# A change to a kernel

A Trainium2 kernel in raw Bass. Each change is traced through the code before it is run; then its result is given, and at the end why.

## The inputs

From the reference program:

~~~python
kernel_name = 'mk_adj_ffn_d1_adj_r2_e4d03a'
~~~

The reference program's inputs, by name, type and shape:

~~~text
x: float32 [16, 512, 256]
adj: float32 [16, 512, 512]
L0_gnn_W1: float32 [512, 256]
L0_gnn_b1: float32 [512]
L0_gnn_gamma: float32 [512]
L0_gnn_beta: float32 [512]
L0_gnn_W2: float32 [256, 512]
L0_gnn_b2: float32 [256]
L0_ffn_weight: float32 [256, 256]
~~~

## The kernel

This version passes the check below. Parts that the changes do not touch are left out, as marked.

~~~python
import concourse.bass as bass
from concourse import mybir
from concourse.alu_op_type import AluOpType as ALU
from contextlib import ExitStack
def adjacency_gnn_then_fp8_ffn(nc, x, adj, W1, b1, gamma, beta, W2, b2, ffn_w, out):
    FP32, FP16, BF16, U32 = mybir.dt.float32, mybir.dt.float16, mybir.dt.bfloat16, mybir.dt.uint32
    ACT = mybir.ActivationFunctionType
    AX = mybir.AxisListType
    ALL_REDUCE_MAX = bass.bass_isa.ReduceOp.max
    PART = 128
    G, C, D = x.shape
    F = W1.shape[0]
    TILES = C // PART
    DT = D // PART
    FT = F // PART
    assert (TILES, DT, FT) == (4, 2, 4) and G % 2 == 0 and G >= 6 and W2.shape == (D, F) and ffn_w.shape == (D, D)
    PAIRS = TILES // 2
    EPS = 1e-5
    FP8_MAX = 448.0
    AMAX_FLOOR = 1e-12
    SMALLEST = 1.2e-38
    M_SCALE = 64.0
    Z_DOWN = 1.0 / 16.0
    Z_SCALE = M_SCALE * Z_DOWN
    W_SCALE = 256.0
    X_DOWN = 1.0 / 16.0
    X_SCALE = W_SCALE * X_DOWN
    EXPONENT = 0x7F800000
    WEIGHT_FLOOR = 1e-30
    ROUND_FLOOR = 1.5 * 2.0 ** -6
    ROUND_SCALE = float(2 ** 20 - 1)
    W_PAD = 4
    U_STRIDE = D + 2
    x_dram = x.rearrange("g (p k) d -> g p k d", k=TILES)
    adj_dram = adj.rearrange("g (p k) e -> g p k e", k=TILES)
    out_dram = out.rearrange("g (p k) d -> g p k d", k=TILES)
    edge_w_dram = adj[:, 0, :]
    with ExitStack() as ctx:
        def sb(name, shape, dt):
            return ctx.enter_context(nc.sbuf_tensor(name, shape, dt))
        rows = sb("rows", [PART, 240], FP32)
        taken = [0]
        def small(*shape):
            size = 1
            for s in shape:
                size *= s
            at, taken[0] = taken[0], taken[0] + size
            part = rows[:, at:at + size]
            return part if len(shape) == 1 else part.rearrange("p (a b) -> p a b", b=shape[1])
        def sem(name):
            return ctx.enter_context(nc.semaphore(name))
        x1 = sb("x1", [PART, G, TILES, D], FP32)
# ... lines 53 to 55 left out
        w2_hi = sb("w2_hi", [PART, FT, D], FP16)
        w2_lo = sb("w2_lo", [PART, FT, D], FP16)
# ... lines 58 to 61 left out
        beta_col = sb("beta_col", [PART, FT], FP32)
        ident = sb("ident", [PART, PART], FP32)
# ... lines 64 to 69 left out
        adj_in = sb("adj_in", [PART, TILES, C], FP32)
        H = [sb(f"H{p}", [PART, TILES, C], FP16) for p in range(2)]
        HT = [sb(f"HT{p}", [PART, TILES, C], FP16) for p in range(2)]
        u = sb("u", [PART, TILES, D], FP32)
        u_hi = sb("u_hi", [PART, TILES, U_STRIDE], FP16)
        u_lo = sb("u_lo", [PART, TILES, D], FP16)
        m_hi = sb("m_hi", [PART, TILES, D], FP16)
        m_lo = sb("m_lo", [PART, TILES, D], FP16)
# ... lines 78 to 94 left out
        count64 = small(TILES)
        binv64 = small(TILES)
# ... lines 97 to 117 left out
        w_amax = small(4)
# ... lines 119 to 122 left out
        w_mul = small(4)
        dinv_mul = small(2)
        bias_mul = small(1)
        bias_col = small(DT)
# ... lines 127 to 131 left out
        w2T_raw = setup[:, 3072:4096].rearrange("p (k d) -> p k d", k=FT)
        w2g_raw = setup[:, 4096:5120].rearrange("p (k d) -> p k d", k=FT)
        edge_rows = setup[:, 5120:5632]
# ... lines 135 to 140 left out
        ffn_raw = setup[:, 7168:7680]
# ... lines 142 to 145 left out
        q_nat = [HT[p][:, 0:2, :].rearrange("p a b -> p (a b)").bitcast(BF16) for p in range(2)]
        qT = [HT[p][:, 2:4, :].bitcast(BF16) for p in range(2)]
        bank = [ctx.enter_context(nc.psum_tensor(f"bank{i}", [PART, 512], FP32)) for i in range(8)]
        p_banks = [bank[0], bank[1], bank[2], bank[0]]
        p2_banks = [bank[1], bank[2], bank[0], bank[1]]
        o_banks = [bank[2], bank[0], bank[1], bank[2]]
        t_banks = [bank[3], bank[4], bank[5], bank[3]]
# ... lines 153 to 159 left out
        x_in, adj_fetched = sem("x_in"), sem("adj_fetched")
        w1_in, w2_in, ffn_in, edge_in, vec_in = sem("w1_in"), sem("w2_in"), sem("ffn_in"), sem("edge_in"), sem("vec_in")
        ident_zero, ident_done, consts_done, ident16_done = sem("ident_zero"), sem("ident_done"), sem("consts_done"), sem("ident16_done")
        edge_rows_zero, edge_rows_T, setup_vec = sem("edge_rows_zero"), sem("edge_rows_T"), sem("setup_vec")
        w1_T, w2_T, bias_T = sem("w1_T"), sem("w2_T"), sem("bias_T")
        w1T_copied, w2T_copied = sem("w1T_copied"), sem("w2T_copied")
        amax_rows, amax_all, scales_done = sem("amax_rows"), sem("amax_all"), sem("scales_done")
        w2g_done, bias_col_psum, bias_col_done, bias_out = sem("w2g_done"), sem("bias_col_psum"), sem("bias_col_done"), sem("bias_out")
        w1_hi_done, w2_hi_done, weights_done, edge_w_done, bias_done = (
            sem("w1_hi_done"), sem("w2_hi_done"), sem("weights_done"), sem("edge_w_done"), sem("bias_done"))
# ... lines 170 to 174 left out
        H_done, HT_psum, HT_done, edge_w_copied = sem("H_done"), sem("HT_psum"), sem("HT_done"), sem("edge_w_copied")
        p_psum, binv_done, m_hi_done, m_lo_done = sem("p_psum"), sem("binv_done"), sem("m_hi_done"), sem("m_lo_done")
        z_psum, z_hi_done, z_lo_done = sem("z_psum"), sem("z_hi_done"), sem("z_lo_done")
        d_psum, dve_chain = sem("d_psum"), sem("dve_chain")
# ... lines 179 to 191 left out
        def wait(eng, semaphore, count):
            if isinstance(count, int) and count <= 0:
                return
            eng.wait_ge(semaphore, count)
        def run_steps(eng, step):
            for n in range(3):
                step(n, n % 2, n)
            with eng.Fori(3, G - 2, 2) as n:
                step(n, 1, None)
                step(n + 1, 0, None)
            for n in range(G - 1, G + 2):
                step(n, n % 2, n)
        def run_ffn_steps(eng, step):
            for n in range(2):
                step(n, n % 2, n)
            with eng.Fori(2, G - 3, 2) as n:
                step(n, 0, None)
                step(n + 1, 1, None)
            for n in range(G - 2, G + 2):
                step(n, n % 2, n)
        def first_order(at):
            if at == 1:
                return ((True, (0, 1, 2, 3)), (False, (0, 1, 2, 3)))
            return ((True, (0, 1, 2)), (False, (0, 1, 2)), (True, (3,)), (False, (3,)))
        def live(at, g_ahead):
            return at is None or 0 <= at + g_ahead < G
        @block.sync
        def _(sp):
            sp.dma_start(x1[:, 0, :, :], x_dram[0]).then_inc(x_in, 16)
            sp.dma_start(adj_in[:, :, :], adj_dram[0]).then_inc(adj_fetched, 16)
            sp.dma_start(w1_raw, W1.rearrange("(k p) d -> p k d", p=PART)).then_inc(w1_in, 16)
            sp.dma_start(w2_raw, W2.rearrange("(k p) f -> p k f", p=PART)).then_inc(w2_in, 16)
            sp.dma_start(ffn_raw.rearrange("p (k d) -> p k d", k=DT), ffn_w.rearrange("(k p) d -> p k d", p=PART)).then_inc(ffn_in, 16)
            def fetch(g):
                wait(sp, x_in, 16 * g)
                sp.dma_start(x1[:, bass.ds(g, 1), :, :], x_dram[bass.ds(g, 1)].rearrange("g p k d -> p g k d")).then_inc(x_in, 16)
                wait(sp, H_done, g)
                sp.dma_start(adj_in[:, :, :], adj_dram[bass.ds(g, 1)].rearrange("g p k e -> p (g k) e")).then_inc(adj_fetched, 16)
            with sp.Fori(1, G) as g:
                fetch(g)
            with sp.Fori(0, G) as g:
                sp.wait_ge(y_done, (g + 1) * PAIRS)
                sp.dma_start(out_dram[bass.ds(g, 1)].rearrange("g p k d -> p g k d"), x1[:, bass.ds(g, 1), :, :]).then_inc(out_stored, 16)
            sp.wait_ge(out_stored, 16 * G)
        @block.gpsimd
        def _(pool):
# ... lines 238 to 247 left out
            def x_inverse_std(g):
                pool.wait_ge(x_moments, g + 1)
                nc.gpsimd.tensor_tensor(x_var[:, :], x_mv[:, :, 1], eps_col[:, :], ALU.add).then_inc(x_var_done, 1)
                pool.wait_ge(x_var_done, g + 1)
                nc.gpsimd.tensor_tensor(x_rstd[:, :], x_var[:, :], minus_half[:, :], ALU.pow).then_inc(x_rstd_done, 1)
            def u_low(g):
                pool.wait_ge(u_hi_done, g + 1)
                wait(pool, p_psum, TILES * g)
                nc.gpsimd.tensor_tensor(u_lo[:, :, :], u[:, :, :], u_hi[:, :, 0:D], ALU.subtract).then_inc(u_lo_done, 1)
            def make_base(g):
                nc.gpsimd.tensor_tensor(u[:, :, :], u[:, :, :], b2_all[:, :].unsqueeze(1).to_broadcast([PART, TILES, D]), ALU.add).then_inc(base_half, 1)
                pool.wait_ge(base_half, g + 1)
                nc.gpsimd.tensor_tensor(pool_gate[:, :], eps_col[:, :], eps_col[:, :], ALU.add)
                base = x1[:, bass.ds(g, 1), :, :].rearrange("p g k d -> p (g k) d")
                nc.gpsimd.tensor_tensor(base, base, u[:, :, :], ALU.add).then_inc(base_done, 1)
            def fetch_edge_w(g):
                wait(pool, d_psum, g)
                nc.gpsimd.tensor_copy(edge_w_now[:, :, :], edge_w[:, :, bass.ds(g, 1), :].rearrange("p k g c -> p (k g) c")).then_inc(edge_w_copied, 1)
            def normalise_h(g):
                pool.wait_ge(sq_done, TILES * (g + 1))
                nc.gpsimd.tensor_tensor(h_var[:, :], h_sq[:, :], one_by_f[:, :], ALU.mult).then_inc(h_var_done, 1)
                pool.wait_ge(h_var_done, 2 * g + 1)
                nc.gpsimd.tensor_tensor(h_var[:, :], h_var[:, :], eps_col[:, :], ALU.add).then_inc(h_var_done, 1)
                pool.wait_ge(h_var_done, 2 * g + 2)
                nc.gpsimd.tensor_tensor(h_rstd[:, :], h_var[:, :], minus_half[:, :], ALU.pow).then_inc(h_rstd_done, 1)
                pool.wait_ge(h_rstd_done, g + 1)
                nc.gpsimd.tensor_tensor(h_shift[:, :], h_neg_mean[:, :], h_rstd[:, :], ALU.mult).then_inc(h_shift_done, 1)
                pool.wait_ge(h_shift_done, g + 1)
                nc.gpsimd.tensor_tensor(pool_gate[:, :], eps_col[:, :], eps_col[:, :], ALU.add)
                for t in (2, 3):
                    nc.gpsimd.tensor_scalar(h[:, t, :], h[:, t, :], h_rstd[:, t:t + 1], h_shift[:, t:t + 1], ALU.mult, ALU.add).then_inc(h_done_pool, 1)
            def v_inverse_std(g):
                pool.wait_ge(v_moments, g + 1)
                nc.gpsimd.tensor_tensor(v_var[:, :], v_mv[:, :, 1], eps_col[:, :], ALU.add).then_inc(v_var_done, 1)
                nc.gpsimd.tensor_scalar(v_neg_mean[:, :], v_mv[:, :, 0], -1.0, 0.0, ALU.mult, ALU.add).then_inc(v_var_done, 1)
                pool.wait_ge(v_var_done, 2 * (g + 1))
                nc.gpsimd.tensor_tensor(v_rstd[:, :], v_var[:, :], minus_half[:, :], ALU.pow).then_inc(v_rstd_done, 1)
                pool.wait_ge(v_rstd_done, g + 1)
                nc.gpsimd.tensor_tensor(v_shift[:, :], v_neg_mean[:, :], v_rstd[:, :], ALU.mult).then_inc(v_shift_done, 1)
# ... lines 287 to 295 left out
            def step(n, par, at):
# ... lines 297 to 303 left out
                if at == 0:
                    pool.wait_ge(w2T_copied, PAIRS)
                    nc.gpsimd.tensor_tensor(w2g_raw, w2T_raw, gamma_col[:, :].unsqueeze(2).to_broadcast([PART, FT, D]),
                                            ALU.mult).then_inc(w2g_done, 1)
                if live(at, 0):
                    normalise_h(n)
                if at == 0:
                    pool.wait_ge(amax_rows, 4)
                    nc.gpsimd.partition_all_reduce(w_amax_all[:, 1:4], w_amax[:, 1:4], PART, ALL_REDUCE_MAX).then_inc(amax_all, 1)
                    make_base(1)
                if live(at, -1):
                    v_inverse_std(n - 1)
            run_steps(pool, step)
            pool.wait_ge(row_amax_done, 1)
            nc.gpsimd.partition_all_reduce(ffn_scale[:, 1:2], ffn_scale[:, 0:1], PART, ALL_REDUCE_MAX).then_inc(all_amax_done, 1)
            def ffn_step(n, par, at):
                if live(at, 0):
                    pool.wait_ge(q_sum_done, n + 1)
                    wait(pool, qT_psum, n - 1)
                    nc.gpsimd.tensor_tensor(q_nat[par], q_sum[par], q_rounder[par], ALU.subtract).then_inc(q_done, 1)
            run_ffn_steps(pool, ffn_step)
        @block.scalar
        def _(act):
# ... lines 327 to 333 left out
            def u_high(g):
                act.wait_ge(u_done, TILES * (g + 1))
                wait(act, p_psum, TILES * g)
                nc.scalar.activation(u_hi[:, :, 0:D], u[:, :, :], ACT.Copy).then_inc(u_hi_done, 1)
# ... lines 338 to 341 left out
            def step(n, par, at):
                for is_m, tiles in first_order(at):
                    for j in tiles:
                        if is_m and live(at, 0):
                            act.wait_ge(binv_done, TILES * n + j + 1)
                            nc.scalar.activation(m_hi[:, j, :], p_banks[j][:, 0:D], ACT.Copy, scale=binv64[:, j:j + 1]).then_inc(m_hi_done, 1)
                        if not is_m and live(at, -1):
                            act.wait_ge(hT_psum, TILES * (n - 1) + j + 1)
                            nc.scalar.activation(hT_hi[:, j, :], t_banks[j][:, :], ACT.Copy).then_inc(hT_hi_done, 1)
                if at == 0:
                    act.wait_ge(scales_done, 1)
                    for k in range(DT):
                        nc.scalar.activation(w1_hi[:, k, :], w1T_raw[:, k, :], ACT.Copy, scale=w_mul[:, 0:1]).then_inc(w1_hi_done, 1)
                if at == 1:
                    act.wait_ge(scales_done, 2)
                    nc.scalar.activation(w2_hi[:, :, :], w2g_raw, ACT.Copy, scale=w_mul[:, 1:2]).then_inc(w2_hi_done, 1)
                if live(at, 0):
                    for k in range(DT):
                        act.wait_ge(z_psum, DT * n + k + 1)
                        nc.scalar.activation(z_hi[:, k, :], z_banks[k][:, :], ACT.Copy, scale=Z_DOWN).then_inc(z_hi_done, 1)
                if at == 0:
                    for q in range(PAIRS):
# ... lines 364 to 382 left out
                for is_m, t in ((True, 0), (True, 1), (False, 0), (True, 2), (False, 1), (True, 3), (False, 2), (False, 3)):
                    if (is_m, t) == (False, 0) and live(at, 0):
                        act.wait_ge(mean_done, n + 1)
                    if is_m and live(at, -1):
                        act.wait_ge(p2_psum, TILES * (n - 1) + t + 1)
                        nc.scalar.activation(m_hi[:, t, :], p2_banks[t][:, 0:D], ACT.Copy, scale=binv[1 - par][:, t:t + 1]).then_inc(m2_hi_done, 1)
                    if not is_m and live(at, 0):
                        nc.scalar.activation(squares[t], h[:, t, :], ACT.Square, bias=h_neg_mean[:, t:t + 1],
                                             accum_out=h_sq[:, t:t + 1]).then_inc(sq_done, 1)
                if live(at, 0):
                    act.wait_ge(h_shift_done, n + 1)
                    for t in range(2):
                        nc.scalar.activation(h[:, t, :], h[:, t, :], ACT.Identity,
                                             bias=h_shift[:, t:t + 1], scale=h_rstd[:, t:t + 1]).then_inc(h_done, 1)
            run_steps(act, step)
            act.wait_ge(ffn_scales_done, 1)
            def magnitude(g, par, first):
                if not first:
                    act.wait_ge(q_rounder_done, g - 1)
                nc.scalar.activation(q_abs[par], v[:, bass.ds(g, 1), :, :].rearrange("p g k d -> p (g k d)"), ACT.Abs,
                                     scale=ffn_scale[:, 4:5]).then_inc(q_abs_done, 1)
            magnitude(0, 0, True)
            magnitude(1, 1, True)
            def ffn_step(n, par, at):
                if live(at, 2):
                    magnitude(n + 2, par, False)
                if live(at, 0):
                    act.wait_ge(qT_psum, n + 1)
                    wait(act, y_psum, PAIRS * (n - 1))
                    nc.scalar.activation(qT[par], qT_banks[par][:, :].bitcast(BF16).rearrange("p (k c) -> p k c", k=DT),
                                         ACT.Copy).then_inc(qT_done, 1)
            run_ffn_steps(act, ffn_step)
        @block.vector
        def _(dve):
            chain = [0]
            def link(ins, k=1):
                chain[0] += k
                ins.then_inc(setup_vec, 1)
                dve.wait_ge(setup_vec, chain[0])
# ... lines 422 to 427 left out
            def x_statistics(g):
                dve.wait_ge(x_in, 16 * (g + 1))
                nc.vector.memset(dve_gate[:, 0:1], 0.0)
                for t in range(TILES):
                    nc.vector.bn_stats(x_six[:, t, :], x1[:, bass.ds(g, 1), t, :].rearrange("p g d -> p (g d)")).then_inc(x_six_done, 1)
                dve.wait_ge(x_six_done, TILES * (g + 1))
                nc.vector.memset(dve_gate[:, 1:2], 0.0)
                for t in range(TILES):
                    ins = nc.vector.bn_aggr(x_mv[:, t, :], x_six[:, t, :])
                ins.then_inc(x_moments, 1)
            def make_u(g):
                dve.wait_ge(x_rstd_done, g + 1)
                wait(dve, base_done, g)
                for t in range(TILES):
                    nc.vector.tensor_scalar(u[:, t, :], x1[:, bass.ds(g, 1), t, :].rearrange("p g d -> p (g d)"),
                                            x_mv[:, t, 0:1], x_rstd[:, t:t + 1], ALU.subtract, ALU.mult).then_inc(u_done, 1)
            def make_mask(g, par):
                dve.wait_ge(adj_fetched, 16 * (g + 1))
                nc.vector.tensor_scalar(H[par][:, :, :], adj_in[:, :, :], 0.0, None, ALU.not_equal).then_inc(H_done, 1)
            x_statistics(0)
            make_u(0)
            make_mask(0, 0)
            dve.wait_ge(edge_rows_T, 1)
            edge_psum = bank[7][:, :].rearrange("p (k c) -> p k c", k=TILES)[:, :, 0:G]
            link(nc.vector.tensor_copy(edge_cols, edge_psum))
            nc.vector.tensor_copy(edge_w[:, :, :, 0], edge_cols).then_inc(edge_w_done, 1)
            dve.wait_ge(edge_w_done, 1)
            link(nc.vector.tensor_tensor(edge_rest, edge_cols, edge_w[:, :, :, 0], ALU.subtract))
            nc.vector.tensor_copy(edge_w[:, :, :, 1], edge_rest).then_inc(edge_w_done, 1)
            dve.wait_ge(edge_w_done, 2)
            link(nc.vector.tensor_tensor(edge_rest2, edge_rest, edge_w[:, :, :, 1], ALU.subtract))
            nc.vector.tensor_copy(edge_w[:, :, :, 2], edge_rest2).then_inc(edge_w_done, 1)
            dve.wait_ge(w1_in, 16)
            nc.vector.tensor_reduce(w_amax[:, 0:1], w1_raw, AX.XY, ALU.max, apply_absolute_value=True).then_inc(amax_rows, 1)
            x_statistics(1)
            def scale_w1():
                dve.wait_ge(amax_all, 1)
                link(nc.vector.tensor_scalar(w_safe[:, 0:1], w_amax_all[:, 0:1], WEIGHT_FLOOR, None, ALU.max))
                link(nc.vector.tensor_scalar(w_pow2[:, 0:1].bitcast(U32), w_safe[:, 0:1].bitcast(U32), EXPONENT, None, ALU.bitwise_and))
                link(nc.vector.reciprocal(w_inv[:, 0:1], w_pow2[:, 0:1]))
                nc.vector.tensor_scalar(w_mul[:, 0:1], w_inv[:, 0:1], W_SCALE, None, ALU.mult).then_inc(scales_done, 1)
                link(nc.vector.tensor_scalar(dinv_mul[:, 0:1], w_pow2[:, 0:1], 1.0 / (Z_SCALE * W_SCALE), None, ALU.mult))
            def magnitudes():
                dve.wait_ge(w2g_done, 1)
                nc.vector.tensor_reduce(w_amax[:, 1:2], w2g_raw, AX.XY, ALU.max, apply_absolute_value=True).then_inc(amax_rows, 1)
                dve.wait_ge(ffn_in, 16)
                nc.vector.tensor_reduce(w_amax[:, 3:4], ffn_raw, AX.X, ALU.max, apply_absolute_value=True).then_inc(amax_rows, 1)
                link(nc.vector.tensor_reduce(w_amax[:, 2:3], bias_col[:, :], AX.X, ALU.max, apply_absolute_value=True))
                nc.vector.tensor_scalar(w_amax[:, 2:3], w_amax[:, 2:3], 1.0 / F, None, ALU.mult).then_inc(amax_rows, 1)
            def scale_w2():
                dve.wait_ge(amax_all, 2)
                link(nc.vector.tensor_tensor(w_safe[:, 1:2], w_amax_all[:, 1:2], w_amax_all[:, 2:3], ALU.max))
                link(nc.vector.tensor_scalar(w_safe[:, 1:2], w_safe[:, 1:2], WEIGHT_FLOOR, None, ALU.max))
                link(nc.vector.tensor_scalar(w_pow2[:, 1:2].bitcast(U32), w_safe[:, 1:2].bitcast(U32), EXPONENT, None, ALU.bitwise_and))
                link(nc.vector.reciprocal(w_inv[:, 1:2], w_pow2[:, 1:2]))
                nc.vector.tensor_scalar(w_mul[:, 1:2], w_inv[:, 1:2], W_SCALE, None, ALU.mult).then_inc(scales_done, 1)
                nc.vector.tensor_scalar(bias_mul[:, :], w_inv[:, 1:2], X_SCALE, None, ALU.mult)
                link(nc.vector.tensor_scalar(dinv_mul[:, 1:2], w_pow2[:, 1:2], 1.0 / X_SCALE, None, ALU.mult))
                nc.vector.tensor_scalar(dinv2[0][:, :], dinv[:, :], dinv_mul[:, 1:2], None, ALU.mult).then_inc(dinv2_done, 1)
                link(nc.vector.tensor_scalar(bias_f, bias_f, bias_mul[:, :], None, ALU.mult))
                link(nc.vector.tensor_copy(bias_hi_f, bias_f))
                link(nc.vector.tensor_tensor(bias_lo_f, bias_f, bias_hi_f, ALU.subtract))
                for q in range(PAIRS):
                    nc.vector.tensor_copy(bias_row[0:1, q, :], bias_hi_f[0:1, :]).then_inc(bias_done, 1)
                    nc.vector.tensor_copy(bias_row[32:33, q, :], bias_lo_f[32:33, :]).then_inc(bias_done, 1)
            def round_ffn_weight():
                link(nc.vector.tensor_scalar(w_safe[:, 3:4], w_amax_all[:, 3:4], AMAX_FLOOR, None, ALU.max))
                link(nc.vector.reciprocal(w_inv[:, 3:4], w_safe[:, 3:4]))
                link(nc.vector.tensor_scalar(w_mul[:, 3:4], w_inv[:, 3:4], FP8_MAX, None, ALU.mult))
                link(nc.vector.reciprocal(ffn_scale[:, 6:7], w_mul[:, 3:4]))
                link(nc.vector.tensor_scalar(wq_in, ffn_raw, w_mul[:, 3:4], None, ALU.mult))
                link(nc.vector.scalar_tensor_tensor(wq_rounder, wq_in, -1.0, wq_in, ALU.mult, ALU.max))
                link(nc.vector.tensor_scalar(wq_rounder, wq_rounder, ROUND_FLOOR, ROUND_SCALE, ALU.max, ALU.mult))
                link(nc.vector.tensor_tensor(wq_sum, wq_in, wq_rounder, ALU.add))
                link(nc.vector.tensor_tensor(wq[:, :, :].rearrange("p k d -> p (k d)"), wq_sum, wq_rounder, ALU.subtract))
            def step(n, par, at):
                def maskT_out(j):
                    dve.wait_ge(HT_psum, 2 * n + j + 1)
                    nc.vector.tensor_copy(HT[par][:, 2 * j:2 * j + 2, :].rearrange("p a c -> p (a c)"),
                                          ht_banks[j][:, :].bitcast(FP16)).then_inc(HT_done, 1)
                def m_low(j):
                    dve.wait_ge(m_hi_done, TILES * n + j + 1)
                    nc.vector.scalar_tensor_tensor(m_lo[:, j, :], p_banks[j][:, 0:D], binv64[:, j:j + 1], m_hi[:, j, :],
                                                   ALU.mult, ALU.subtract).then_inc(m_lo_done, 1)
                def h_low(t):
                    dve.wait_ge(hT_hi_done, TILES * (n - 1) + t + 1)
                    nc.vector.tensor_tensor(hT_lo[:, t, :], t_banks[t][:, :], hT_hi[:, t, :], ALU.subtract).then_inc(hT_lo_done, 1)
                def invert_count(j):
                    dve.wait_ge(p_psum, TILES * n + j + 1)
                    nc.vector.tensor_scalar(count64[:, j:j + 1], p_banks[j][:, D:D + 1], 1.0, 1.0 / M_SCALE, ALU.max, ALU.mult).then_inc(dve_chain, 1)
                    dve.wait_ge(dve_chain, 5 * n + j + 1)
                    nc.vector.reciprocal(binv64[:, j:j + 1], count64[:, j:j + 1]).then_inc(binv_done, 1)
                m_before_h = ((maskT_out, 0), (invert_count, 0), (invert_count, 1), (m_low, 0), (invert_count, 2), (m_low, 1), (m_low, 2))
                h_before_m = ((h_low, 0), (h_low, 1))
                m_last = ((invert_count, 3), (maskT_out, 1), (m_low, 3))
                h_last = ((h_low, 2), (h_low, 3))
                order = m_before_h + m_last + h_before_m + h_last if at == 1 else m_before_h + h_before_m + m_last + h_last
                for work, j in order:
                    if at == 1 and (work, j) == (h_low, 0):
                        scale_w2()
                    if live(at, -1 if work is h_low else 0):
                        work(j)
                if at == 0:
                    scale_w1()
                if at == 1:
                    dve.wait_ge(w2_hi_done, 1)
                    nc.vector.scalar_tensor_tensor(w2_lo[:, :, :], w2g_raw, w_mul[:, 1:2], w2_hi[:, :, :],
                                                   ALU.mult, ALU.subtract).then_inc(weights_done, 1)
                if at == G:
                    round_ffn_weight()
                if live(at, 0):
# ... lines 539 to 544 left out
                    for t in range(TILES):
                        ins = nc.vector.bn_aggr(v_mv[:, t, :], v_six[:, t, :])
                    ins.then_inc(v_moments, 1)
                if live(at, 1) and at != 0:
                    x_statistics(n + 1)
                if at == 0:
                    for k in range(DT):
                        dve.wait_ge(w1_hi_done, k + 1)
                        nc.vector.scalar_tensor_tensor(w1_lo[:, k, :], w1T_raw[:, k, :], w_mul[:, 0:1], w1_hi[:, k, :],
                                                       ALU.mult, ALU.subtract).then_inc(weights_done, 1)
                if live(at, 0):
                    for k in range(DT):
                        dve.wait_ge(z_hi_done, DT * n + k + 1)
                        nc.vector.scalar_tensor_tensor(z_lo[:, k, :], z_banks[k][:, :], Z_DOWN, z_hi[:, k, :],
                                                       ALU.mult, ALU.subtract).then_inc(z_lo_done, 1)
                if live(at, 1):
                    make_u(n + 1)
                if live(at, 0):
                    dve.wait_ge(d_psum, n + 1)
                    nc.vector.tensor_reduce(deg[:, :], d_bank[:, 0:TILES * W_PAD].rearrange("p (k c) -> p k c", c=W_PAD), AX.X, ALU.add).then_inc(deg_steps, 1)
                    dve.wait_ge(deg_steps, 4 * n + 1)
                    nc.vector.tensor_scalar(deg_pos[:, :], deg[:, :], 0.0, None, ALU.is_gt)
# ... lines 567 to 584 left out
                if live(at, 0):
                    dve.wait_ge(dinv1_done, n + 1)
                    if at == 0:
                        dve.wait_ge(vec_in, 64)
                    for t in range(TILES):
                        if at == 0 and t == 2:
                            dve.wait_ge(bias_col_psum, 1)
                            nc.vector.tensor_copy(bias_col[:, :], bank[0][:, 0:DT]).then_inc(bias_col_done, 1)
                        dve.wait_ge(a_psum, TILES * n + t + 1)
                        nc.vector.scalar_tensor_tensor(h[:, t, :], a_banks[t][:, :], dinv1[:, t:t + 1], b1_all[:, :],
                                                       ALU.mult, ALU.add).then_inc(a_done, 1)
                    dve.wait_ge(relu_done, TILES * (n + 1))
                    nc.vector.tensor_scalar(h_neg_mean[:, :], h_sum[:, :], -1.0 / F, None, ALU.mult).then_inc(mean_done, 1)
                if live(at, -1):
                    for t in range(TILES):
                        dve.wait_ge(m2_hi_done, TILES * (n - 1) + t + 1)
                        nc.vector.scalar_tensor_tensor(m_lo[:, t, :], p2_banks[t][:, 0:D], binv[1 - par][:, t:t + 1], m_hi[:, t, :],
                                                       ALU.mult, ALU.subtract).then_inc(m2_lo_done, 1)
                if live(at, 1):
                    make_mask(n + 1, 1 - par)
                if at == 0:
                    dve.wait_ge(bias_T, 1)
                    nc.vector.tensor_copy(bias_f, bank[0][:, D:2 * D]).then_inc(bias_out, 1)
                    magnitudes()
                if live(at, -1):
                    dve.wait_ge(base_done, n)
                    dve.wait_ge(dinv2_done, n)
# ... lines 612 to 632 left out
            def rounder(g, par):
                dve.wait_ge(q_abs_done, g + 1)
                nc.vector.tensor_scalar(q_rounder[par], q_abs[par], ROUND_FLOOR, ROUND_SCALE, ALU.max, ALU.mult).then_inc(q_rounder_done, 1)
# ... lines 636 to 652 left out
        def _(pe):
            pe.wait_ge(ident_done, 1)
            pe.wait_ge(edge_in, 16)
            for k in range(TILES):
                ins = nc.tensor.transpose(bank[7][:, PART * k:PART * (k + 1)], edge_rows[:, PART * k:PART * (k + 1)], ident[:, :])
            ins.then_inc(edge_rows_T, 1)
            pe.wait_ge(w1_in, 16)
            for k in range(DT):
# ... lines 661 to 665 left out
            def step(n, par, at):
                mask, maskT, old_mask, old_maskT = H[par], HT[par], H[1 - par], HT[1 - par]
                if live(at, 0):
                    pe.wait_ge(H_done, n + 1)
                    wait(pe, deg_steps, 4 * n - 3)
                    if at == 0:
                        pe.wait_ge(edge_w_done, 3)
                    for j in range(2):
                        for e in range(2):
                            for t in range(TILES):
# ... lines 676 to 680 left out
                    if at == 1:
                        pe.wait_ge(bias_out, 1)
                def edge_sums(j):
                    if j < 3:
                        wait(pe, x1_done, TILES * (n - 2) + j + 2)
                    else:
                        pe.wait_ge(m_lo_done, TILES * n + 1)
                    for k in range(TILES):
                        nc.tensor.matmul(p_banks[j][:, 0:D + 1], mask[:, k, PART * j:PART * (j + 1)], u_hi[:, k, 0:D + 1],
                                         start=(k == 0), stop=False)
                        ins = nc.tensor.matmul(p_banks[j][:, 0:D], mask[:, k, PART * j:PART * (j + 1)], u_lo[:, k, :],
                                               start=False, stop=(k == TILES - 1))
                    ins.then_inc(p_psum, 1)
                def transpose_h(t):
                    pe.wait_ge((h_done, h_done_pool)[t // 2], 2 * (n - 1) + t % 2 + 1)
                    if t == 3:
                        pe.wait_ge(hT_lo_done, TILES * (n - 1) + 1)
                    for k in range(FT):
                        ins = nc.tensor.transpose(t_banks[t][:, PART * k:PART * (k + 1)], h[:, t, PART * k:PART * (k + 1)], ident[:, :])
                    ins.then_inc(hT_psum, 1)
# ... lines 701 to 755 left out
                if live(at, 0):
                    if at == 0:
                        pe.wait_ge(weights_done, DT)
                    pe.wait_ge(z_lo_done, DT * (n + 1))
                    for t in range(TILES):
                        if at == 0 and t == 2:
                            pe.wait_ge(vec_in, 64)
                            pe.wait_ge(w2T_copied, PAIRS)
                            pe.wait_ge(m_lo_done, TILES)
                            for o in range(DT):
                                for f in range(FT):
                                    ins = nc.tensor.matmul(bank[0][:, o:o + 1], w2T_raw[:, f, PART * o:PART * (o + 1)], beta_col[:, f:f + 1],
                                                           start=(f == 0), stop=(f == FT - 1))
                            ins.then_inc(bias_col_psum, 1)
                        if at == 0 and t == 3:
                            pe.wait_ge(bias_col_done, 1)
                            for o in range(DT):
                                ins = nc.tensor.matmul(bank[0][:, D + PART * o:D + PART * (o + 1)], bias_col[:, o:o + 1].to_broadcast([PART, PART]),
                                                       ident[:, :], start=True, stop=True)
                            ins.then_inc(bias_T, 1)
                        if t in (1, 2):
                            wait(pe, xw_lo_done, PAIRS * (n - 1) + t)
                        if t == 3:
                            pe.wait_ge(a_done, TILES * n + 1)
# ... lines 780 to 782 left out
                            nc.tensor.matmul(a_banks[t][:, :], hi, w1_lo[:, k, :], start=False, stop=False)
                            ins = nc.tensor.matmul(a_banks[t][:, :], lo, w1_hi[:, k, :], start=False, stop=(k == DT - 1))
                        ins.then_inc(a_psum, 1)
                if live(at, -1):
                    pe.wait_ge(xw_lo_done, PAIRS * n)
                    for j in range(TILES):
                        if j < 3:
# ... lines 790 to 819 left out
            def transpose_q(g, par):
                pe.wait_ge(q_done, g + 1)
                for k in range(DT):
                    for t in range(TILES):
                        ins = nc.tensor.transpose(qT_banks[par][:, :].bitcast(BF16)[:, C * k + PART * t:C * k + PART * (t + 1)],
                                                  q_nat[par][:, D * t + PART * k:D * t + PART * (k + 1)], ident_bf[:, :])
                ins.then_inc(qT_psum, 1)
            def ffn_step(n, par, at):
                if live(at, 0):
                    transpose_q(n, par)
                    pe.wait_ge(qT_done, n + 1)
                    for q in range(PAIRS):
                        wait(pe, y_done, PAIRS * (n - 2) + q + 1)
                        for tt in range(2):
                            t = 2 * q + tt
                            for k in range(DT):
                                ins = nc.tensor.matmul(y_banks[par][q][:, D * tt:D * (tt + 1)], qT[par][:, k, PART * t:PART * (t + 1)], wq[:, k, :],
                                                       start=(k == 0), stop=(k == DT - 1))
                        ins.then_inc(y_psum, 1)
            pe.wait_ge(x1_done, TILES * G)
            run_ffn_steps(pe, ffn_step)
_INS = ["x", "adj", "L0_gnn_W1", "L0_gnn_b1", "L0_gnn_gamma", "L0_gnn_beta", "L0_gnn_W2", "L0_gnn_b2", "L0_ffn_weight"]
def kernel(**inputs):
# ... lines 843 to 848 left out
    for name in _INS:
        a = _np.ascontiguousarray(inputs[name])
        arrays[f"in_{name}_dram"] = a
        args.append(nc.dram_tensor(f"in_{name}_dram", a.shape, _mybir.dt.from_np(a.dtype), kind="ExternalInput").ap())
    shape = arrays["in_x_dram"].shape
    args.append(nc.dram_tensor("out_0_dram", shape, _mybir.dt.float32, kind="ExternalOutput").ap())
# ... lines 855 to 858 left out
~~~

## The check

Each version is built for the chip and then run in the instruction-level simulator with its race detector on. The run must end, and the outputs must be finite and agree with the reference within bounds. A version can fail by a data race, a semaphore race, a deadlock, NaN or inf, wrong values, a read of memory that it has not written, or a refusal by the build. The simulator fills memory that was never written with NaN and refuses most reads of bytes that still belong to an earlier tile.

## Change 1, to the kernel above

~~~diff
--- before.py
+++ after.py
@@ -146,7 +146,8 @@
         q_nat = [HT[p][:, 0:2, :].rearrange("p a b -> p (a b)").bitcast(BF16) for p in range(2)]
         qT = [HT[p][:, 2:4, :].bitcast(BF16) for p in range(2)]
         bank = [ctx.enter_context(nc.psum_tensor(f"bank{i}", [PART, 512], FP32)) for i in range(8)]
-        p_banks = [bank[0], bank[1], bank[2], bank[0]]
+        def p_bank(j, at):
+            return bank[7] if (j, at) == (3, 1) else bank[j % 3]
         p2_banks = [bank[1], bank[2], bank[0], bank[1]]
         o_banks = [bank[2], bank[0], bank[1], bank[2]]
         t_banks = [bank[3], bank[4], bank[5], bank[3]]
@@ -217,18 +218,22 @@
             return at is None or 0 <= at + g_ahead < G
         @block.sync
         def _(sp):
-            sp.dma_start(x1[:, 0, :, :], x_dram[0]).then_inc(x_in, 16)
-            sp.dma_start(adj_in[:, :, :], adj_dram[0]).then_inc(adj_fetched, 16)
+            def fetch_x(g):
+                wait(sp, x_in, 16 * g)
+                sp.dma_start(x1[:, bass.ds(g, 1), :, :], x_dram[bass.ds(g, 1)].rearrange("g p k d -> p g k d")).then_inc(x_in, 16)
+            def fetch_adj(g):
+                wait(sp, H_done, g)
+                sp.dma_start(adj_in[:, :, :], adj_dram[bass.ds(g, 1)].rearrange("g p k e -> p (g k) e")).then_inc(adj_fetched, 16)
+            fetch_x(0)
+            fetch_adj(0)
             sp.dma_start(w1_raw, W1.rearrange("(k p) d -> p k d", p=PART)).then_inc(w1_in, 16)
+            fetch_x(1)
             sp.dma_start(w2_raw, W2.rearrange("(k p) f -> p k f", p=PART)).then_inc(w2_in, 16)
             sp.dma_start(ffn_raw.rearrange("p (k d) -> p k d", k=DT), ffn_w.rearrange("(k p) d -> p k d", p=PART)).then_inc(ffn_in, 16)
-            def fetch(g):
-                wait(sp, x_in, 16 * g)
-                sp.dma_start(x1[:, bass.ds(g, 1), :, :], x_dram[bass.ds(g, 1)].rearrange("g p k d -> p g k d")).then_inc(x_in, 16)
-                wait(sp, H_done, g)
-                sp.dma_start(adj_in[:, :, :], adj_dram[bass.ds(g, 1)].rearrange("g p k e -> p (g k) e")).then_inc(adj_fetched, 16)
-            with sp.Fori(1, G) as g:
-                fetch(g)
+            with sp.Fori(1, G - 1) as g:
+                fetch_adj(g)
+                fetch_x(g + 1)
+            fetch_adj(G - 1)
             with sp.Fori(0, G) as g:
                 sp.wait_ge(y_done, (g + 1) * PAIRS)
                 sp.dma_start(out_dram[bass.ds(g, 1)].rearrange("g p k d -> p g k d"), x1[:, bass.ds(g, 1), :, :]).then_inc(out_stored, 16)
@@ -305,11 +310,11 @@
                     pool.wait_ge(w2T_copied, PAIRS)
                     nc.gpsimd.tensor_tensor(w2g_raw, w2T_raw, gamma_col[:, :].unsqueeze(2).to_broadcast([PART, FT, D]),
                                             ALU.mult).then_inc(w2g_done, 1)
-                if live(at, 0):
-                    normalise_h(n)
-                if at == 0:
                     pool.wait_ge(amax_rows, 4)
                     nc.gpsimd.partition_all_reduce(w_amax_all[:, 1:4], w_amax[:, 1:4], PART, ALL_REDUCE_MAX).then_inc(amax_all, 1)
+                if live(at, 0):
+                    normalise_h(n)
+                if at == 0:
                     make_base(1)
                 if live(at, -1):
                     v_inverse_std(n - 1)
@@ -344,7 +349,7 @@
                     for j in tiles:
                         if is_m and live(at, 0):
                             act.wait_ge(binv_done, TILES * n + j + 1)
-                            nc.scalar.activation(m_hi[:, j, :], p_banks[j][:, 0:D], ACT.Copy, scale=binv64[:, j:j + 1]).then_inc(m_hi_done, 1)
+                            nc.scalar.activation(m_hi[:, j, :], p_bank(j, at)[:, 0:D], ACT.Copy, scale=binv64[:, j:j + 1]).then_inc(m_hi_done, 1)
                         if not is_m and live(at, -1):
                             act.wait_ge(hT_psum, TILES * (n - 1) + j + 1)
                             nc.scalar.activation(hT_hi[:, j, :], t_banks[j][:, :], ACT.Copy).then_inc(hT_hi_done, 1)
@@ -352,9 +357,6 @@
                     act.wait_ge(scales_done, 1)
                     for k in range(DT):
                         nc.scalar.activation(w1_hi[:, k, :], w1T_raw[:, k, :], ACT.Copy, scale=w_mul[:, 0:1]).then_inc(w1_hi_done, 1)
-                if at == 1:
-                    act.wait_ge(scales_done, 2)
-                    nc.scalar.activation(w2_hi[:, :, :], w2g_raw, ACT.Copy, scale=w_mul[:, 1:2]).then_inc(w2_hi_done, 1)
                 if live(at, 0):
                     for k in range(DT):
                         act.wait_ge(z_psum, DT * n + k + 1)
@@ -389,6 +391,9 @@
                     if not is_m and live(at, 0):
                         nc.scalar.activation(squares[t], h[:, t, :], ACT.Square, bias=h_neg_mean[:, t:t + 1],
                                              accum_out=h_sq[:, t:t + 1]).then_inc(sq_done, 1)
+                if at == 0:
+                    act.wait_ge(scales_done, 2)
+                    nc.scalar.activation(w2_hi[:, :, :], w2g_raw, ACT.Copy, scale=w_mul[:, 1:2]).then_inc(w2_hi_done, 1)
                 if live(at, 0):
                     act.wait_ge(h_shift_done, n + 1)
                     for t in range(2):
@@ -448,7 +453,7 @@
             make_u(0)
             make_mask(0, 0)
             dve.wait_ge(edge_rows_T, 1)
-            edge_psum = bank[7][:, :].rearrange("p (k c) -> p k c", k=TILES)[:, :, 0:G]
+            edge_psum = bank[2][:, :].rearrange("p (k c) -> p k c", k=TILES)[:, :, 0:G]
             link(nc.vector.tensor_copy(edge_cols, edge_psum))
             nc.vector.tensor_copy(edge_w[:, :, :, 0], edge_cols).then_inc(edge_w_done, 1)
             dve.wait_ge(edge_w_done, 1)
@@ -459,7 +464,6 @@
             nc.vector.tensor_copy(edge_w[:, :, :, 2], edge_rest2).then_inc(edge_w_done, 1)
             dve.wait_ge(w1_in, 16)
             nc.vector.tensor_reduce(w_amax[:, 0:1], w1_raw, AX.XY, ALU.max, apply_absolute_value=True).then_inc(amax_rows, 1)
-            x_statistics(1)
             def scale_w1():
                 dve.wait_ge(amax_all, 1)
                 link(nc.vector.tensor_scalar(w_safe[:, 0:1], w_amax_all[:, 0:1], WEIGHT_FLOOR, None, ALU.max))
@@ -470,8 +474,6 @@
             def magnitudes():
                 dve.wait_ge(w2g_done, 1)
                 nc.vector.tensor_reduce(w_amax[:, 1:2], w2g_raw, AX.XY, ALU.max, apply_absolute_value=True).then_inc(amax_rows, 1)
-                dve.wait_ge(ffn_in, 16)
-                nc.vector.tensor_reduce(w_amax[:, 3:4], ffn_raw, AX.X, ALU.max, apply_absolute_value=True).then_inc(amax_rows, 1)
                 link(nc.vector.tensor_reduce(w_amax[:, 2:3], bias_col[:, :], AX.X, ALU.max, apply_absolute_value=True))
                 nc.vector.tensor_scalar(w_amax[:, 2:3], w_amax[:, 2:3], 1.0 / F, None, ALU.mult).then_inc(amax_rows, 1)
             def scale_w2():
@@ -507,14 +509,14 @@
                                           ht_banks[j][:, :].bitcast(FP16)).then_inc(HT_done, 1)
                 def m_low(j):
                     dve.wait_ge(m_hi_done, TILES * n + j + 1)
-                    nc.vector.scalar_tensor_tensor(m_lo[:, j, :], p_banks[j][:, 0:D], binv64[:, j:j + 1], m_hi[:, j, :],
+                    nc.vector.scalar_tensor_tensor(m_lo[:, j, :], p_bank(j, at)[:, 0:D], binv64[:, j:j + 1], m_hi[:, j, :],
                                                    ALU.mult, ALU.subtract).then_inc(m_lo_done, 1)
                 def h_low(t):
                     dve.wait_ge(hT_hi_done, TILES * (n - 1) + t + 1)
                     nc.vector.tensor_tensor(hT_lo[:, t, :], t_banks[t][:, :], hT_hi[:, t, :], ALU.subtract).then_inc(hT_lo_done, 1)
                 def invert_count(j):
                     dve.wait_ge(p_psum, TILES * n + j + 1)
-                    nc.vector.tensor_scalar(count64[:, j:j + 1], p_banks[j][:, D:D + 1], 1.0, 1.0 / M_SCALE, ALU.max, ALU.mult).then_inc(dve_chain, 1)
+                    nc.vector.tensor_scalar(count64[:, j:j + 1], p_bank(j, at)[:, D:D + 1], 1.0, 1.0 / M_SCALE, ALU.max, ALU.mult).then_inc(dve_chain, 1)
                     dve.wait_ge(dve_chain, 5 * n + j + 1)
                     nc.vector.reciprocal(binv64[:, j:j + 1], count64[:, j:j + 1]).then_inc(binv_done, 1)
                 m_before_h = ((maskT_out, 0), (invert_count, 0), (invert_count, 1), (m_low, 0), (invert_count, 2), (m_low, 1), (m_low, 2))
@@ -523,16 +525,10 @@
                 h_last = ((h_low, 2), (h_low, 3))
                 order = m_before_h + m_last + h_before_m + h_last if at == 1 else m_before_h + h_before_m + m_last + h_last
                 for work, j in order:
-                    if at == 1 and (work, j) == (h_low, 0):
-                        scale_w2()
                     if live(at, -1 if work is h_low else 0):
                         work(j)
                 if at == 0:
                     scale_w1()
-                if at == 1:
-                    dve.wait_ge(w2_hi_done, 1)
-                    nc.vector.scalar_tensor_tensor(w2_lo[:, :, :], w2g_raw, w_mul[:, 1:2], w2_hi[:, :, :],
-                                                   ALU.mult, ALU.subtract).then_inc(weights_done, 1)
                 if at == G:
                     round_ffn_weight()
                 if live(at, 0):
@@ -545,9 +541,11 @@
                     for t in range(TILES):
                         ins = nc.vector.bn_aggr(v_mv[:, t, :], v_six[:, t, :])
                     ins.then_inc(v_moments, 1)
-                if live(at, 1) and at != 0:
+                if live(at, 1):
                     x_statistics(n + 1)
                 if at == 0:
+                    dve.wait_ge(ffn_in, 16)
+                    nc.vector.tensor_reduce(w_amax[:, 3:4], ffn_raw, AX.X, ALU.max, apply_absolute_value=True).then_inc(amax_rows, 1)
                     for k in range(DT):
                         dve.wait_ge(w1_hi_done, k + 1)
                         nc.vector.scalar_tensor_tensor(w1_lo[:, k, :], w1T_raw[:, k, :], w_mul[:, 0:1], w1_hi[:, k, :],
@@ -559,6 +557,8 @@
                                                        ALU.mult, ALU.subtract).then_inc(z_lo_done, 1)
                 if live(at, 1):
                     make_u(n + 1)
+                if at == 0:
+                    make_mask(1, 1)
                 if live(at, 0):
                     dve.wait_ge(d_psum, n + 1)
                     nc.vector.tensor_reduce(deg[:, :], d_bank[:, 0:TILES * W_PAD].rearrange("p (k c) -> p k c", c=W_PAD), AX.X, ALU.add).then_inc(deg_steps, 1)
@@ -587,25 +587,29 @@
                     if at == 0:
                         dve.wait_ge(vec_in, 64)
                     for t in range(TILES):
-                        if at == 0 and t == 2:
-                            dve.wait_ge(bias_col_psum, 1)
-                            nc.vector.tensor_copy(bias_col[:, :], bank[0][:, 0:DT]).then_inc(bias_col_done, 1)
                         dve.wait_ge(a_psum, TILES * n + t + 1)
                         nc.vector.scalar_tensor_tensor(h[:, t, :], a_banks[t][:, :], dinv1[:, t:t + 1], b1_all[:, :],
                                                        ALU.mult, ALU.add).then_inc(a_done, 1)
                     dve.wait_ge(relu_done, TILES * (n + 1))
                     nc.vector.tensor_scalar(h_neg_mean[:, :], h_sum[:, :], -1.0 / F, None, ALU.mult).then_inc(mean_done, 1)
+                if at == 0:
+                    dve.wait_ge(bias_col_psum, 1)
+                    nc.vector.tensor_copy(bias_col[:, :], bank[0][:, 0:DT]).then_inc(bias_col_done, 1)
                 if live(at, -1):
                     for t in range(TILES):
                         dve.wait_ge(m2_hi_done, TILES * (n - 1) + t + 1)
                         nc.vector.scalar_tensor_tensor(m_lo[:, t, :], p2_banks[t][:, 0:D], binv[1 - par][:, t:t + 1], m_hi[:, t, :],
                                                        ALU.mult, ALU.subtract).then_inc(m2_lo_done, 1)
-                if live(at, 1):
+                if live(at, 1) and at != 0:
                     make_mask(n + 1, 1 - par)
                 if at == 0:
+                    magnitudes()
                     dve.wait_ge(bias_T, 1)
                     nc.vector.tensor_copy(bias_f, bank[0][:, D:2 * D]).then_inc(bias_out, 1)
-                    magnitudes()
+                    scale_w2()
+                    dve.wait_ge(w2_hi_done, 1)
+                    nc.vector.scalar_tensor_tensor(w2_lo[:, :, :], w2g_raw, w_mul[:, 1:2], w2_hi[:, :, :],
+                                                   ALU.mult, ALU.subtract).then_inc(weights_done, 1)
                 if live(at, -1):
                     dve.wait_ge(base_done, n)
                     dve.wait_ge(dinv2_done, n)
@@ -654,7 +658,7 @@
             pe.wait_ge(ident_done, 1)
             pe.wait_ge(edge_in, 16)
             for k in range(TILES):
-                ins = nc.tensor.transpose(bank[7][:, PART * k:PART * (k + 1)], edge_rows[:, PART * k:PART * (k + 1)], ident[:, :])
+                ins = nc.tensor.transpose(bank[2][:, PART * k:PART * (k + 1)], edge_rows[:, PART * k:PART * (k + 1)], ident[:, :])
             ins.then_inc(edge_rows_T, 1)
             pe.wait_ge(w1_in, 16)
             for k in range(DT):
@@ -668,8 +672,6 @@
                 if live(at, 0):
                     pe.wait_ge(H_done, n + 1)
                     wait(pe, deg_steps, 4 * n - 3)
-                    if at == 0:
-                        pe.wait_ge(edge_w_done, 3)
                     for j in range(2):
                         for e in range(2):
                             for t in range(TILES):
@@ -681,14 +683,18 @@
                     if at == 1:
                         pe.wait_ge(bias_out, 1)
                 def edge_sums(j):
+                    if at == 0 and j == 2:
+                        pe.wait_ge(edge_w_done, 3)
                     if j < 3:
                         wait(pe, x1_done, TILES * (n - 2) + j + 2)
+                    elif at == 1:
+                        pe.wait_ge(HT_done, 2 * (n + 1))
                     else:
                         pe.wait_ge(m_lo_done, TILES * n + 1)
                     for k in range(TILES):
-                        nc.tensor.matmul(p_banks[j][:, 0:D + 1], mask[:, k, PART * j:PART * (j + 1)], u_hi[:, k, 0:D + 1],
+                        nc.tensor.matmul(p_bank(j, at)[:, 0:D + 1], mask[:, k, PART * j:PART * (j + 1)], u_hi[:, k, 0:D + 1],
                                          start=(k == 0), stop=False)
-                        ins = nc.tensor.matmul(p_banks[j][:, 0:D], mask[:, k, PART * j:PART * (j + 1)], u_lo[:, k, :],
+                        ins = nc.tensor.matmul(p_bank(j, at)[:, 0:D], mask[:, k, PART * j:PART * (j + 1)], u_lo[:, k, :],
                                                start=False, stop=(k == TILES - 1))
                     ins.then_inc(p_psum, 1)
                 def transpose_h(t):
@@ -758,21 +764,6 @@
                         pe.wait_ge(weights_done, DT)
                     pe.wait_ge(z_lo_done, DT * (n + 1))
                     for t in range(TILES):
-                        if at == 0 and t == 2:
-                            pe.wait_ge(vec_in, 64)
-                            pe.wait_ge(w2T_copied, PAIRS)
-                            pe.wait_ge(m_lo_done, TILES)
-                            for o in range(DT):
-                                for f in range(FT):
-                                    ins = nc.tensor.matmul(bank[0][:, o:o + 1], w2T_raw[:, f, PART * o:PART * (o + 1)], beta_col[:, f:f + 1],
-                                                           start=(f == 0), stop=(f == FT - 1))
-                            ins.then_inc(bias_col_psum, 1)
-                        if at == 0 and t == 3:
-                            pe.wait_ge(bias_col_done, 1)
-                            for o in range(DT):
-                                ins = nc.tensor.matmul(bank[0][:, D + PART * o:D + PART * (o + 1)], bias_col[:, o:o + 1].to_broadcast([PART, PART]),
-                                                       ident[:, :], start=True, stop=True)
-                            ins.then_inc(bias_T, 1)
                         if t in (1, 2):
                             wait(pe, xw_lo_done, PAIRS * (n - 1) + t)
                         if t == 3:
@@ -783,6 +774,19 @@
                             nc.tensor.matmul(a_banks[t][:, :], hi, w1_lo[:, k, :], start=False, stop=False)
                             ins = nc.tensor.matmul(a_banks[t][:, :], lo, w1_hi[:, k, :], start=False, stop=(k == DT - 1))
                         ins.then_inc(a_psum, 1)
+                if at == 0:
+                    pe.wait_ge(vec_in, 64)
+                    pe.wait_ge(w2T_copied, PAIRS)
+                    for o in range(DT):
+                        for f in range(FT):
+                            ins = nc.tensor.matmul(bank[0][:, o:o + 1], w2T_raw[:, f, PART * o:PART * (o + 1)], beta_col[:, f:f + 1],
+                                                   start=(f == 0), stop=(f == FT - 1))
+                    ins.then_inc(bias_col_psum, 1)
+                    pe.wait_ge(bias_col_done, 1)
+                    for o in range(DT):
+                        ins = nc.tensor.matmul(bank[0][:, D + PART * o:D + PART * (o + 1)], bias_col[:, o:o + 1].to_broadcast([PART, PART]),
+                                               ident[:, :], start=True, stop=True)
+                    ins.then_inc(bias_T, 1)
                 if live(at, -1):
                     pe.wait_ge(xw_lo_done, PAIRS * n)
                     for j in range(TILES):
~~~

### Trace

1. Hunks in order.
- `p_banks` becomes `p_bank(j, at)`: bank 7 for (3, 1), otherwise `bank[j % 3]`.
- sync: `fetch` is split into `fetch_x` and `fetch_adj`, with `fetch_x(1)` ahead of `w2_raw`; `x_in`, `adj_fetched`, `H_done`.
- pool: the second all-reduce (`amax_rows` 4, `amax_all`) goes ahead of `normalise_h(0)`.
- scalar: `m_hi` reads `p_bank`; `w2_hi` moves from step 1 to the end of step 0, ahead of `h_shift_done`.
- vector setup: `edge_psum` moves from bank 7 to bank 2; `x_statistics(1)` moves into step 0; the ffn amax leaves `magnitudes`.
- vector step: `m_low` and `invert_count` read `p_bank`; `scale_w2` and `w2_lo` move to the end of step 0; `make_mask(1, 1)` is earlier; the `bias_col` copy comes after the `a` loop; `magnitudes` comes ahead of `bias_T`.
- tensor: edge transposes go to bank 2; the `edge_w_done` wait moves to `edge_sums(2)`; `edge_sums(3)` at step 1 waits on `HT_done`; the bias matmuls come after the `a` loop, without the `m_lo_done` wait.

2. Sync queue. `fetch_x(0)` and `fetch_adj(0)` have count 0, so `wait` returns. `fetch_x(1)` waits `x_in` 16. In the loop, g=1 waits `H_done` 1 and loads adj 1, then waits `x_in` 32 and loads x 2. The last trip, g=G-2, loads x G-1; `fetch_adj(G-1)` follows. Only one x DMA is in flight at a time, so no count can be filled by a later transfer. Can x come too late? x(g+1) needs `H_done` g, which is the mask of g-1, made by the end of step g-2; `x_statistics(g+1)` runs in step g. No cycle here.

3. `bank[2]` for the edge rows. PE writes four 128-column transposes (512 fp32, one bank), and DVE copies them after `edge_rows_T`. `edge_sums(2)` at step 0 is the first `p_bank` write of bank 2, and it waits `edge_w_done` 3. That increment comes after `link(nc.vector.tensor_copy(edge_cols, edge_psum))`, whose completion DVE waited for. The p-sum reuse is therefore ordered. Whether the w1 transposes touch bank 2 is in left-out lines.

4. Step 0 on DVE. `scale_w1` waits `amax_all` 1, and `x_statistics(1)` now follows it. Could the pool wait for `x_moments` 2 before it raises `amax_all` to 1? The place of the first all-reduce is left out (lines 287 to 303), so this stays open. `make_mask(1, 1)` waits `adj_fetched` 32, which needs only `H_done` 1, already given in setup. The first reads of H[1] that can be seen are in step 1, after `H_done` 2.

5. The amax exchange. Pool waits `amax_rows` 4: one from w1 in setup, one from ffn in step 0, two from `magnitudes()`. DVE reaches `magnitudes()` after four `a_psum`, `relu_done` and `bias_col_psum`; none of the printed producers needs `normalise_h(0)`. Pool then raises `amax_all` to 2, `scale_w2` raises `scales_done` to 2, and scalar, past its squares, writes `w2_hi`. DVE waits `w2_hi_done` 1. Pool goes on to `normalise_h(0)` with `sq_done` 4, issued by scalar before the `w2_hi` wait. The chain has no ring among these lines.

6. Bias matmuls in bank 0. The `m_lo_done` 4 wait is gone. Do readers of `p_bank(3, 0)` = bank 0 remain? PE has passed `z_lo_done` 2. Before its `z_lo` work, DVE issued `scale_w1` with linked waits behind `m_low(3)`; moreover the z product consumes `m_lo`, though its wait is in left-out lines 701 to 755. At step 1 PE waits `bias_out` 1 before the edge sums overwrite bank 0, as printed. `bias_col` is read by PE only after `bias_col_done`, so that handshake is intact.

7. `edge_sums(3)` at step 1, n=1. New lines on PE:
`elif at == 1:` / `pe.wait_ge(HT_done, 2 * (n + 1))`
The count is 4. The printed increments of `HT_done` are in `maskT_out(j)`: `ht_banks[j][:, :].bitcast(FP16)).then_inc(HT_done, 1)`, with j = 0 and 1. Step 0 takes it to 2, `maskT_out(0)` of step 1 to 3, `maskT_out(1)` of step 1 to 4. The matmuls of `edge_sums(3)`, and their `ins.then_inc(p_psum, 1)`, stand behind that wait.

8. When does DVE reach `maskT_out(1)` in step 1? At `at == 1`, `order = m_before_h + m_last + h_before_m + h_last`. Executed by hand: `maskT_out(0)` (`HT_done` 3), `invert_count(0)`, `invert_count(1)`, `m_low(0)`, `invert_count(2)`, `m_low(1)`, `m_low(2)`, then `m_last = ((invert_count, 3), (maskT_out, 1), (m_low, 3))`, which the diff leaves as it was.
`invert_count(3)` starts with `dve.wait_ge(p_psum, TILES * n + j + 1)`, which is 8. The printed source of `p_psum` is one increment per `edge_sums`: 4 after step 0, 7 after sums 0 to 2 of step 1. The eighth is `edge_sums(3)`.

9. Is the ring closed? PE holds at `HT_done` 4 with the value 3. DVE holds at `p_psum` 8 with the value 7. `maskT_out(1)` sits behind the DVE wait in one in-order queue, and `edge_sums(3)` sits behind the PE wait in PE's stream. The former wait, `m_lo_done` `TILES * n + 1` = 5, was met by `m_low(0)`, which precedes `invert_count(3)`; that made the old order live. Could another engine raise `HT_done`? `maskT_out` already covers both halves of HT, and no other increment is printed, so a total of two per step fits the constant. Placing the `edge_sums(3)` call elsewhere in the left-out PE order does not help, because DVE needs its increment before `maskT_out(1)` in any case.

10. Remaining places. For n=0 and for later steps `edge_sums(3)` still waits `m_lo_done`, so only step 1 has the ring. Scalar at step 1 reads `p_bank(3, 1)` after `binv_done` 8, which never comes, so it stalls too. Pool and sync follow, and `out_stored` never reaches `16 * G`.

11. Forecast. The PE and DVE waits of step 1 form a two-member ring that holds on every schedule, not merely some. The open order of step 4 could only give an earlier stall of the same kind. No ordering fault or bad value is shown by the printed lines before it. The run should stop in step 1, with PE on `HT_done` and DVE on `p_psum`.

Verdict before the run: it deadlocks (chance of passing: 3 in 100).

### Result

The version failed with a data race.

~~~text
RaceCondition: Single-core race (core 0)
READ(rows) without proper synchronization with prior op WRITE(rows) which is DVE instruction #79, but this READ is only synchronized with DVE instructions through #77.
Prior Instruction I-1087 : DVE TensorCopy wait:S[bias_col_psum]>=1 out=[dt.float32@rows_set+223:[[240, 128], [1, 2]]] in=[dt.float32@bank0_set:[[512, 128], [1, 2]]]  update:S[bias_col_done]++1
Current Instruction I-1090 : DVE TensorReduce out=[dt.float32@rows_set+198:[[240, 128], [1, 1]]] in=[dt.float32@rows_set+223:[[240, 128], [1, 2]]] op=AluOpType.max axis=AxisListType.X apply_absolute_value=True  update:S[setup_vec]++1
~~~

## Trying a fix

The message names a DVE write of `rows` at +223, the `bias_col` copy #79, and the TensorReduce I-1090 reading it; that read is synchronized with DVE only through #77. The change put `magnitudes()` ahead of the `bias_T` wait. That wait used to cover the copy, because PE raises `bias_T` only after `bias_col_done`; `w2g_done` does not cover it. The reduce needs the copy's completion: a wait on `bias_col_done` 1 directly before it supplies this and keeps the new order. Behind this fault stands the ring of trace steps 7 to 9: PE waits `HT_done` 4 before `edge_sums(3)`, while DVE waits `p_psum` 8 before `maskT_out(1)`. Putting `maskT_out` first in `m_last` breaks it and keeps bank 7.

~~~diff
--- before.py
+++ after.py
@@ -475,4 +475,5 @@
                 dve.wait_ge(w2g_done, 1)
                 nc.vector.tensor_reduce(w_amax[:, 1:2], w2g_raw, AX.XY, ALU.max, apply_absolute_value=True).then_inc(amax_rows, 1)
+                dve.wait_ge(bias_col_done, 1)
                 link(nc.vector.tensor_reduce(w_amax[:, 2:3], bias_col[:, :], AX.X, ALU.max, apply_absolute_value=True))
                 nc.vector.tensor_scalar(w_amax[:, 2:3], w_amax[:, 2:3], 1.0 / F, None, ALU.mult).then_inc(amax_rows, 1)
@@ -522,5 +523,5 @@
                 m_before_h = ((maskT_out, 0), (invert_count, 0), (invert_count, 1), (m_low, 0), (invert_count, 2), (m_low, 1), (m_low, 2))
                 h_before_m = ((h_low, 0), (h_low, 1))
-                m_last = ((invert_count, 3), (maskT_out, 1), (m_low, 3))
+                m_last = ((maskT_out, 1), (invert_count, 3), (m_low, 3))
                 h_last = ((h_low, 2), (h_low, 3))
                 order = m_before_h + m_last + h_before_m + h_last if at == 1 else m_before_h + h_before_m + m_last + h_last
~~~

The copy itself raises `bias_col_done`, so the new wait adds no ring. `maskT_out(1)` then needs only `HT_psum`, whose transposes likely stand in the left-out lines at the head of PE's step, before every edge sum. `HT_done` 4 can then arrive and release the eighth `p_psum`. The open risk is the left-out bank lists: another use of bank 7 or bank 2, or a missing wait in step 1, could show next. Chance of passing: 79 in 100.

The patched version passed the check.

The run confirms that both edits together pass; it was not run on a chip. The wait on `bias_col_done` cures the race, because the copy itself raises that count. The `m_last` edit was not tested alone, so the ring and its cure rest on the printed lines. It also puts `maskT_out(1)` ahead of `invert_count(3)` in all steps, though the ring is in step 1. The place of the `HT_psum` transposes was a guess at left-out lines.

## Why change 1 failed

The deciding rule is in the Trainium skill, on the page for VectorE: the DRAIN does not make a same-engine read-after-write safe. Before the change the wait for the fourth `a_psum` gave the same order as `bias_T`. The change took that order away too, because it moved the `bias_col` copy and the wait of TensorE on `bias_col_done` behind the `a` loop. That page also measured that one intervening DVE op removes the stale read, and the `w2g_raw` reduce intervenes here. Harm on a chip is therefore unclear, and not run.

The trace in hindsight. Step 6 stopped short. Its words are true of TensorE, but it closed `bias_col` with "is read by PE only after `bias_col_done`, so that handshake is intact", and took TensorE for the only reader that mattered. `magnitudes()` reads it on VectorE too. Step 5 walked through that function but counted only `amax_rows`. The diff prints `magnitudes()` moving above `dve.wait_ge(bias_T, 1)`; asking what that wait had ordered would have shown the gap.

Step 11's claim that the printed lines show no ordering fault before the ring is false for that reason. Its forecast that the run stops in step 1, and the verdict of a deadlock, were wrong too: the run ended with a data race in step 0.

The ring of steps 7 to 9 stands on the printed lines and its numbers recount. It lies in step 1, after the race, so no run shows it. The patched version does not have it, because `(maskT_out, 1)` now precedes `(invert_count, 3)`.

To carry over. When a change moves work ahead of a cross-engine wait, list every buffer that wait ordered, including one the same VectorE queue wrote shortly before, because queue order there does not make a read-after-write safe.
